# A change to a kernel

A Trainium2 kernel in Tile. Each change is traced through the code before it is run; then its result is given, and at the end why.

## The inputs

The reference program's inputs, by name, type and shape:

~~~text
x: float32 [2, 128, 64, 64]
L0_conv_embed_w: float32 [128, 128]
L0_conv_embed_b: float32 [128]
L0_conv_outc_w: float32 [128, 128]
L0_conv_outc_b: float32 [128]
L0_conv_ln_g: float32 [2, 128]
L0_conv_ln_b: float32 [2, 128]
L0_conv_in_w: float32 [2, 512, 128]
L0_conv_conv_w: float32 [2, 256, 1, 4]
L0_conv_conv_b: float32 [2, 256]
L0_conv_xproj_w: float32 [2, 40, 256]
L0_conv_dtproj_w: float32 [2, 256, 8]
L0_conv_dtproj_b: float32 [2, 256]
L0_conv_A_log: float32 [2, 256, 16]
L0_conv_ssm_D: float32 [2, 256]
L0_conv_mout_w: float32 [2, 128, 256]
L0_conv_ffn_w1: float32 [2, 512, 128]
L0_conv_ffn_b1: float32 [2, 512]
L0_conv_ffn_w2: float32 [2, 128, 512]
L0_conv_ffn_b2: float32 [2, 128]
L1_conv_Wq: float32 [128, 128, 3, 3]
L1_conv_bq: float32 [128]
L1_conv_Wk: float32 [128, 128, 3, 3]
L1_conv_bk: float32 [128]
L1_conv_Wv: float32 [128, 128, 3, 3]
L1_conv_bv: float32 [128]
L1_conv_Wo: float32 [128, 128, 1, 1]
L1_conv_bo: float32 [128]
L2_conv_wq: float32 [128, 128]
L2_conv_bq: float32 [128]
L2_conv_wk: float32 [128, 128]
L2_conv_bk: float32 [128]
L2_conv_wv: float32 [128, 128]
L2_conv_bv: float32 [128]
L2_conv_gamma: float32 [1]
L3_conv_conv_w: float32 [4, 128, 128, 3, 3]
L3_conv_conv_b: float32 [4, 128]
L3_conv_attn_in_w: float32 [384, 128]
L3_conv_attn_in_b: float32 [384]
L3_conv_attn_out_w: float32 [128, 128]
L3_conv_attn_out_b: float32 [128]
L3_conv_ln_g: float32 [128]
L3_conv_ln_b: float32 [128]
L3_conv_fus_w: float32 [128, 512]
L3_conv_fus_b: float32 [128]
~~~

## The kernel

This version passes the check below. Parts that the changes do not touch are left out, as marked.

~~~python
from contextlib import ExitStack
import concourse.bass as bass
from concourse import mybir
from concourse._compat import with_exitstack
F32 = mybir.dt.float32
AF = mybir.ActivationFunctionType
ALU = mybir.AluOpType
AX = mybir.AxisListType
PSUM = bass.MemoryType.PSUM
ACT = mybir.EngineType.Activation
B, C, H, W = 2, 128, 64, 64
N = H * W
P = 128
CH = 512
NCH = N // CH
RPC = CH // W
NL = 2
DS = 16
DI = 2 * C
NJ = DI // P
R = (C + 15) // 16
NX = R + 2 * DS
KC = 4
NH = 8
HD = C // NH
SCALES = (1, 2, 4, 8)
NS = len(SCALES)
LN_EPS = 1e-5
EXP_LN_SET = "natural_log_exp_and_others"
K_ID, K_CM, K_HS, K_VS, K_ONE = 0, 128, 256, 512, 528
NK = 656
_VEC = [("embed_b", 1), ("outc_b", 1)]
# ... lines 33 to 41 left out
VEC, NV = {}, 0
# ... lines 43 to 45 left out
WL_IN, WL_XP, WL_MO, WL_W1, WL_W2 = 0, 512, 592, 848, 1360
NWL = 1872
WS_O, WS_Q, WS_K, WS_V, WS_IN, WS_OUT, WS_FUS = 0, 128, 256, 384, 512, 896, 1024
NWS = 1536
@with_exitstack
def tile_conv_seq(ctx: ExitStack, tc, x, consts, vecs, wemb, wlay, wconv, wdt, wqkv, wsmall, wms, out):
    nc = tc.nc
    kp = ctx.enter_context(tc.tile_pool(name="const", bufs=1))
    kc = kp.tile([P, NK], F32, name="kc")
    vec = kp.tile([P, NV], F32, name="vec")
    we = kp.tile([P, 2, C], F32, name="we")
    ws = kp.tile([P, NWS], F32, name="ws")
    xt = kp.tile([P, B, H + 2, W + 2], F32, name="xt")
    nc.sync.dma_start(kc, consts)
    nc.sync.dma_start(vec, vecs)
    nc.sync.dma_start(we, wemb)
    def xv(b, c):
        return xt[:, b, 1 + c * RPC : 1 + (c + 1) * RPC, 1 : W + 1]
    def rows(ap):
        return ap.rearrange("p (h w) -> p h w", w=W)
    for b in range(B):
# ... lines 67 to 73 left out
    cm = kc[:, K_CM : K_CM + P]
    ones = kc[:, K_ONE : K_ONE + P]
    def v1(name, i=0):
        return vec[:, VEC[name] + i : VEC[name] + i + 1]
    def pick(row, k, m=P):
        return ident[:k, row : row + 1].to_broadcast([k, m])
    def layer_norm(n, src, centred, dst, g, beta, sp, mm, mmtag, stat, stattag):
        var = stat.tile([8, CH], F32, name="var", tag=stattag)
        for i in range(n):
            pc = mm.tile([P, CH], F32, name="pc", tag=mmtag)
            nc.tensor.matmul(pc, lhsT=cm, rhs=src(i), start=True, stop=True)
            nc.vector.tensor_copy(centred(i), pc)
            sq = sp.tile([P, CH], F32, name="sq", tag="sq", bufs=2)
            nc.scalar.activation(sq, pc, AF.Square)
            at = K_VS + 8 - i
            nc.tensor.matmul(var[:n], lhsT=kc[:, at : at + n], rhs=sq, start=(i == 0), stop=(i == n - 1))
        ve = sp.tile([8, CH], F32, name="ve", tag="ve", bufs=1)
        nc.vector.tensor_scalar(ve[:n], var[:n], LN_EPS, None, ALU.add)
        rs = sp.tile([8, CH], F32, name="rs", tag="rs", bufs=1)
        nc.scalar.activation(rs[:n], ve[:n], AF.Ln)
        nc.scalar.activation(rs[:n], rs[:n], AF.Exp, scale=-0.5)
        nt = sp.tile([8, CH], F32, name="nt", tag="sq", bufs=2)
        nc.vector.tensor_tensor(nt[:n], rs[:n], rs[:n], ALU.mult)
        nc.vector.tensor_tensor(nt[:n], nt[:n], ve[:n], ALU.mult)
        nc.vector.tensor_scalar(nt[:n], nt[:n], -0.5, 1.5, ALU.mult, ALU.add)
        nc.vector.tensor_tensor(rs[:n], rs[:n], nt[:n], ALU.mult)
        for i in range(n):
            pr = mm.tile([P, CH], F32, name="pr", tag=mmtag)
            nc.tensor.matmul(pr, lhsT=pick(i, n), rhs=rs[:n], start=True, stop=True)
            nc.vector.scalar_tensor_tensor(dst(i), centred(i), g, pr, ALU.mult, ALU.mult)
            nc.vector.tensor_scalar(dst(i), dst(i), beta, None, ALU.add)
    with ExitStack() as s, tc.manual_schedule(engines={ACT}):
        wp = s.enter_context(tc.tile_pool(name="l0w", bufs=1))
        sp = s.enter_context(tc.tile_pool(name="l0s", bufs=1))
        mm = s.enter_context(tc.tile_pool(name="l0mm", bufs=2, space=PSUM))
        bc = s.enter_context(tc.tile_pool(name="l0bc", bufs=2, space=PSUM))
        dap = s.enter_context(tc.tile_pool(name="l0da", bufs=3, space=PSUM))
        yp = s.enter_context(tc.tile_pool(name="l0y", bufs=1, space=PSUM))
        sel = wp.tile([P, 32], F32, name="sel")
        nc.vector.tensor_reduce(sel, ident.rearrange("p (q m) -> p m q", q=4), AX.X, ALU.add)
        fsel = wp.tile([P, 4, 4, 32], F32, name="fsel")
        for g in range(4):
            nc.vector.tensor_copy(fsel[:, g], ident[:, 32 * g : 32 * g + 32].unsqueeze(1).to_broadcast([P, 4, 32]))
        bsel = wp.tile([NX, 2 * DS, 32], F32, name="bsel")
        nc.vector.tensor_copy(bsel, ident[:NX, R:NX].unsqueeze(2).to_broadcast([NX, 2 * DS, 32]))
        def four(g):
            return fsel[:, g].rearrange("p q d -> p (q d)")
        def rep(at):
            return bsel[:, at : at + 4].rearrange("p q d -> p (q d)")
        nc.scalar.preload_act_table_set(EXP_LN_SET)
        wl, wu, wd, am = [], [], [], []
        for l in range(NL):
            w = wp.tile([P, NWL], F32, name=f"wl{l}")
            nc.sync.dma_start(w, wlay[l])
            cw = sp.tile([P, KC, DI], F32, name="cw", tag="h", bufs=6)
            nc.sync.dma_start(cw.rearrange("p k d -> p (k d)"), wconv[l : l + 1, :].to_broadcast([P, KC * DI]))
            d = wp.tile([R, DI], F32, name=f"wd{l}")
            nc.sync.dma_start(d, wdt[l])
            u = wp.tile([P, KC, DI], F32, name=f"wu{l}")
            for k in range(KC):
                nc.vector.tensor_tensor(u[:, k, :], w[:, WL_IN : WL_IN + DI], cw[:, k, :], ALU.mult)
            an = wp.tile([P, NJ * DS], F32, name=f"an{l}")
            nc.scalar.activation(an, vec[:, VEC[f"A_log{l}"] : VEC[f"A_log{l}"] + NJ * DS], AF.Exp)
            nc.vector.tensor_scalar(an, an, -1.0, None, ALU.mult)
            a = wp.tile([P, NJ, 4, 4], F32, name=f"am{l}")
            for g in range(4):
                pa = mm.tile([P, NJ, DS], F32, name="pa", tag="mm")
# ... lines 141 to 147 left out
        for b in range(B):
            def tv(c, b=b):
                return xv(b, c)
            for c in range(NCH):
                pe = mm.tile([P, CH], F32, name="pe", tag="mm")
                nc.tensor.matmul(pe, lhsT=we[:, 0, :], rhs=tv(c), start=True, stop=True)
                nc.scalar.activation(tv(c), rows(pe), AF.Identity, bias=v1("embed_b"))
            for l in range(NL):
                w, u_w, d_w, a_l = wl[l], wu[l], wd[l], am[l]
                g, beta = v1(f"ln_g{l}"), v1(f"ln_b{l}")
                xn = sp.tile([P, KC - 1 + N], F32, name="xn", tag="xn")
                nc.gpsimd.memset(xn[:, : KC - 1], 0.0)
                def xc(c, xn=xn):
                    return xn[:, KC - 1 + c * CH : KC - 1 + (c + 1) * CH]
                layer_norm(NCH, tv, xc, xc, g, beta, sp, bc, "bc", mm, "mm")
                carry = sp.tile([P, NJ, 4, 4], F32, name="carry", tag="carry", bufs=2)
                nc.gpsimd.memset(carry, 0.0)
                us, zs, dts, dtus, bcs = {}, {}, {}, {}, {}
                def project(c):
                    us[c] = sp.tile([P, NJ, CH], F32, name="u", tag="u", bufs=2)
                    zs[c] = sp.tile([P, NJ, CH], F32, name="z", tag="z", bufs=2)
                    for j in range(NJ):
                        pu = mm.tile([P, CH], F32, name="pu", tag="mm")
                        for k in range(KC):
                            nc.tensor.matmul(
                                pu, lhsT=u_w[:, k, j * P : (j + 1) * P], rhs=xn[:, c * CH + k : c * CH + k + CH],
                                start=(k == 0), stop=(k == KC - 1),
                            )
                        nc.scalar.activation(us[c][:, j, :], pu, AF.Silu, bias=v1(f"conv_b{l}", j))
                        pz = mm.tile([P, CH], F32, name="pz", tag="mm")
                        at = WL_IN + DI + j * P
                        nc.tensor.matmul(pz, lhsT=w[:, at : at + P], rhs=xc(c), start=True, stop=True)
                        nc.scalar.activation(zs[c][:, j, :], pz, AF.Silu)
                    nc.scalar.preload_act_table_set(EXP_LN_SET)
                def prepare(c):
                    pd = mm.tile([NX, CH], F32, name="pd", tag="mm")
                    for j in range(NJ):
                        at = WL_XP + j * NX
                        nc.tensor.matmul(pd, lhsT=w[:, at : at + NX], rhs=us[c][:, j, :], start=(j == 0), stop=(j == NJ - 1))
                    dbl = sp.tile([NX, CH], F32, name="dbl", tag="dbl", bufs=2)
                    nc.scalar.copy(dbl, pd)
                    bcs[c] = dbl
                    dt = dts[c] = sp.tile([P, NJ, CH], F32, name="dt", tag="dt", bufs=2)
                    dtu = dtus[c] = sp.tile([P, NJ, CH], F32, name="dtu", tag="dtu", bufs=2)
                    e = sp.tile([P, NJ, CH], F32, name="e", tag="e")
                    w1 = sp.tile([P, NJ, CH], F32, name="w1", tag="w1")
                    for j in range(NJ):
                        pt = mm.tile([P, CH], F32, name="pt", tag="mm")
                        nc.tensor.matmul(pt, lhsT=d_w[:, j * P : (j + 1) * P], rhs=dbl[:R], start=True, stop=True)
                        nc.scalar.activation(e[:, j, :], pt, AF.Abs, bias=v1(f"dt_b{l}", j))
                        nc.vector.tensor_scalar(dt[:, j, :], pt, v1(f"dt_b{l}", j), 0.0, ALU.add, ALU.max)
                    nc.scalar.activation(e, e, AF.Exp, scale=-1.0)
                    nc.vector.tensor_scalar(w1, e, 1.0, None, ALU.add)
                    nc.vector.scalar_tensor_tensor(e, w1, 1.0, e, ALU.subtract, ALU.subtract)
                    nc.vector.tensor_tensor(dt, dt, e, ALU.subtract)
                    nc.scalar.activation(w1, w1, AF.Ln)
                    nc.vector.tensor_tensor(dt, dt, w1, ALU.add)
                    nc.vector.tensor_tensor(dtu, dt, us[c], ALU.mult)
                def spread_bc(c):
                    dbl = bcs.pop(c)
                    for i, name in enumerate(("bb", "cb")):
                        o = sp.tile([P, 4, CH], F32, name=name, tag=name)
                        for m in range(4):
                            pb = mm.tile([P, CH], F32, name="pb", tag="mm")
                            nc.tensor.matmul(pb, lhsT=rep(i * DS + 4 * m), rhs=dbl, start=True, stop=True)
                            nc.scalar.copy(o[:, m, :], pb)
                        bcs[c, i] = o
                def scan(c, between):
                    dt, dtu, bb, cb = dts.pop(c), dtus.pop(c), bcs.pop((c, 0)), bcs.pop((c, 1))
                    u, z = us.pop(c), zs.pop(c)
                    for j in range(NJ):
                        py = yp.tile([P, CH], F32, name="py", tag="y")
                        hs = []
                        for g in range(4):
                            pdt = bc.tile([P, CH], F32, name="pdt", tag="bc")
                            nc.tensor.matmul(pdt, lhsT=four(g), rhs=dt[:, j, :], start=True, stop=True)
                            pdu = bc.tile([P, CH], F32, name="pdu", tag="bc")
                            nc.tensor.matmul(pdu, lhsT=four(g), rhs=dtu[:, j, :], start=True, stop=True)
                            h = sp.tile([P, 4, CH], F32, name="h", tag="h", bufs=6)
                            hs.append(h)
                            nc.vector.tensor_tensor(h, bb, pdu.unsqueeze(1).to_broadcast([P, 4, CH]), ALU.mult)
                            for m in range(4):
                                da = dap.tile([P, CH], F32, name="da", tag="da")
                                nc.scalar.activation(da, pdt, AF.Exp, scale=a_l[:, j, g, m : m + 1])
                                nc.vector.tensor_tensor_scan(h[:, m, :], da, h[:, m, :], carry[:, j, g, m : m + 1], ALU.mult, ALU.add)
                            nc.gpsimd.tensor_copy(carry[:, j, g, :].unsqueeze(2), h[:, :, CH - 1 : CH])
                            nc.gpsimd.tensor_tensor(h, h, cb, ALU.mult)
                            between(4 * j + g)
                        for m in range(4):
                            for g in range(4):
                                nc.tensor.matmul(
                                    py[32 * g : 32 * g + 32, :], lhsT=sel, rhs=hs[g][:, m, :], start=(m == 0), stop=(m == 3),
                                    tile_position=(0, 32 * g),
                                )
                        nc.vector.scalar_tensor_tensor(u[:, j, :], u[:, j, :], v1(f"ssm_D{l}", j), py, ALU.mult, ALU.add)
                    nc.gpsimd.tensor_tensor(z, z, u, ALU.mult)
                    po = mm.tile([P, CH], F32, name="po", tag="mm")
                    for j in range(NJ):
                        at = WL_MO + j * P
                        nc.tensor.matmul(po, lhsT=w[:, at : at + P], rhs=z[:, j, :], start=(j == 0), stop=(j == NJ - 1))
                    nc.vector.tensor_tensor(tv(c), tv(c), rows(po), ALU.add)
                project(0)
                prepare(0)
                spread_bc(0)
                for c in range(NCH):
                    def between(i, c=c):
                        if c + 1 < NCH and i == 2:
                            project(c + 1)
                        if c + 1 < NCH and i == 4:
                            prepare(c + 1)
                    scan(c, between)
                    if c + 1 < NCH:
                        spread_bc(c + 1)
                x2 = sp.tile([P, KC - 1 + N], F32, name="x2", tag="xn")
                def x2v(c, x2=x2):
                    return x2[:, KC - 1 + c * CH : KC - 1 + (c + 1) * CH]
                layer_norm(NCH, tv, x2v, x2v, g, beta, sp, bc, "bc", mm, "mm")
                for c in range(NCH):
                    hid = [sp.tile([P, 2, CH], F32, name=f"hid{i}", tag="uz"[i], bufs=2) for i in range(2)]
                    for f in range(4):
                        ph = dap.tile([P, CH], F32, name="ph", tag="da")
                        at = WL_W1 + f * P
                        nc.tensor.matmul(ph, lhsT=w[:, at : at + P], rhs=x2v(c), start=True, stop=True)
                        nc.scalar.activation(hid[f // 2][:, f % 2, :], ph, AF.Gelu, bias=v1(f"ffn_b1{l}", f))
                    pf = mm.tile([P, CH], F32, name="pf", tag="mm")
                    for f in range(4):
                        at = WL_W2 + f * P
                        nc.tensor.matmul(pf, lhsT=w[:, at : at + P], rhs=hid[f // 2][:, f % 2, :], start=(f == 0), stop=(f == 3))
                    nc.vector.scalar_tensor_tensor(tv(c), rows(pf), v1(f"ffn_b2{l}"), tv(c), ALU.add, ALU.add)
                nc.scalar.preload_act_table_set(EXP_LN_SET)
            for c in range(NCH):
                xr = sp.tile([P, CH], F32, name="xr", tag="e" if c % 2 else "w1")
                nc.sync.dma_start(xr, x[b, :, c * RPC : (c + 1) * RPC, :].rearrange("c h w -> c (h w)"))
                po = mm.tile([P, CH], F32, name="po2", tag="mm")
                nc.tensor.matmul(po, lhsT=we[:, 1, :], rhs=tv(c), start=True, stop=True)
                nc.vector.scalar_tensor_tensor(tv(c), rows(po), v1("outc_b"), rows(xr), ALU.add, ALU.add)
    wbig = ctx.enter_context(tc.tile_pool(name="wbig", bufs=1))
    wq = wbig.tile([P, 3, 9, C], F32, name="wq", tag="wbig")
    nc.sync.dma_start(wq, wqkv)
    nc.sync.dma_start(ws, wsmall)
    QG = 256
    with ExitStack() as s:
        sp = s.enter_context(tc.tile_pool(name="ats", bufs=1))
        pss = s.enter_context(tc.tile_pool(name="atps", bufs=2, space=PSUM))
        pst = s.enter_context(tc.tile_pool(name="atpt", bufs=2, space=PSUM))
        psa = s.enter_context(tc.tile_pool(name="atpa", bufs=1, space=PSUM))
        psm = s.enter_context(tc.tile_pool(name="atpm", bufs=1, space=PSUM))
        def attention(b, project, biases, scale, finish):
            q = sp.tile([P, N], F32, name="q", tag="q")
            k = sp.tile([P, N], F32, name="k", tag="k")
            vt = sp.tile([P, N // P, C], F32, name="vt", tag="vt")
            for which in (1, 2, 0):
                for c2 in range(NCH // 2):
                    pp = pss.tile([P, 2, CH], F32, name="pp", tag="s")
# ... lines 302 to 307 left out
                    vs = sp.tile([P, 2, CH], F32, name="vs", tag="vs", bufs=1)
                    nc.scalar.activation(vs, pp, AF.Identity, bias=biases[which])
                    for i in range(2):
                        pt = pst.tile([P, 4, P], F32, name="pvt", tag="t")
# ... lines 312 to 315 left out
            for grp in range(N // QG):
                pts = [sp.tile([P, 4, QG], F32, name="pt", tag="pt", bufs=10) for _ in range(NCH)]
                rec = sp.tile([P, 2], F32, name="rec", tag="rec", bufs=2)
                for it in range(QG // P):
                    qa = grp * QG + it * P
                    sc = sp.tile([P, N], F32, name="sc", tag="sc", bufs=3)
                    mx = sp.tile([P, NCH // 2], F32, name="mx", tag="mx", bufs=3)
                    for c2 in range(NCH // 2):
                        pq = pss.tile([P, 2, CH], F32, name="pq", tag="s")
# ... lines 325 to 329 left out
                    nm = sp.tile([P, 1], F32, name="nm", tag="nm", bufs=3)
                    nc.vector.tensor_reduce(nm, mx, AX.X, ALU.max)
                    nc.vector.tensor_scalar(nm, nm, -scale, None, ALU.mult)
                    sm = sp.tile([P, 1], F32, name="sm", tag="sm", bufs=3)
                    nc.scalar.activation(sc, sc, AF.Exp, bias=nm, scale=scale, accum_out=sm)
                    nc.vector.reciprocal(rec[:, it : it + 1], sm)
                    for c in range(NCH):
                        pt = pst.tile([P, 4, P], F32, name="ptt", tag="t")
# ... lines 338 to 341 left out
                po = psa.tile([P, QG], F32, name="po", tag="acc")
                for jt in range(N // P):
                    nc.tensor.matmul(po, lhsT=vt[:, jt, :], rhs=pts[jt // 4][:, jt % 4, :], start=(jt == 0), stop=(jt == N // P - 1))
                pr = psm.tile([P, QG], F32, name="pr", tag="m")
                for it in range(QG // P):
                    dg = sp.tile([P, P], F32, name="dg", tag="dg", bufs=2)
                    nc.vector.tensor_scalar(dg, ident, rec[:, it : it + 1], None, ALU.mult)
                    nc.tensor.matmul(pr[:, it * P : (it + 1) * P], lhsT=ones, rhs=dg, start=True, stop=True)
                rb = sp.tile([P, QG], F32, name="rb", tag="rb", bufs=2)
                nc.scalar.copy(rb, pr)
                on = sp.tile([P, QG], F32, name="on", tag="on", bufs=2)
                nc.vector.tensor_tensor(on, po, rb, ALU.mult)
                finish(grp, on)
        def xg(b, grp):
            r = QG // W
            return xt[:, b, 1 + grp * r : 1 + (grp + 1) * r, 1 : W + 1]
        for b in range(B):
            def project(which, c, ps, b=b):
                for tap in range(9):
                    dy, dx = divmod(tap, 3)
                    rhs = xt[:, b, c * RPC + dy : (c + 1) * RPC + dy, dx : dx + W]
                    nc.tensor.matmul(ps, lhsT=wq[:, which, tap, :], rhs=rhs, start=(tap == 0), stop=(tap == 8))
            def finish(grp, on, b=b):
                p2 = psm.tile([P, QG], F32, name="p2", tag="m")
                nc.tensor.matmul(p2, lhsT=ws[:, WS_O : WS_O + C], rhs=on, start=True, stop=True)
                nc.vector.scalar_tensor_tensor(xg(b, grp), rows(p2), v1("bo1"), xg(b, grp), ALU.add, ALU.add)
            attention(b, project, [v1("bq1"), v1("bk1"), v1("bv1")], float(C) ** -0.5, finish)
        wm = wbig.tile([P, NS, 9, C], F32, name="wm", tag="wbig")
        nc.sync.dma_start(wm, wms)
        for b in range(B):
            def project(which, c, ps, b=b):
                at = WS_Q + which * C
                nc.tensor.matmul(ps, lhsT=ws[:, at : at + C], rhs=xv(b, c), start=True, stop=True)
            def finish(grp, on, b=b):
                nc.vector.scalar_tensor_tensor(xg(b, grp), rows(on), v1("gamma"), xg(b, grp), ALU.mult, ALU.add)
            attention(b, project, [v1("bq2"), v1("bk2"), v1("bv2")], 1.0, finish)
    with ExitStack() as s:
        sp = s.enter_context(tc.tile_pool(name="mss", bufs=1))
        mm = s.enter_context(tc.tile_pool(name="msmm", bufs=3, space=PSUM))
        st = s.enter_context(tc.tile_pool(name="msst", bufs=1, space=PSUM))
        pbp = s.enter_context(tc.tile_pool(name="mspb", bufs=2, space=PSUM))
        pac = s.enter_context(tc.tile_pool(name="mspa", bufs=2, space=PSUM))
        spread = sp.tile([P, NS, NS, P], F32, name="spread")
# ... lines 385 to 389 left out
        for b in range(B):
            up, dif = {}, {}
            prev, off, cnt = xt[:, b], 1, 1
            for si in range(1, NS):
                sc_ = SCALES[si]
                hh = H // sc_
                t1 = sp.tile([P, 2 * hh, hh], F32, name=f"t1_{si}", tag="prod", bufs=2)
                sm = sp.tile([P, hh, hh], F32, name=f"sm_{si}", tag=f"sum{si}")
# ... lines 398 to 400 left out
                xs = sp.tile([P, hh + 2, hh + 2], F32, name=f"xs_{si}", tag=f"xs{si}")
# ... lines 402 to 404 left out
                fl = sp.tile([P, hh, hh], F32, name=f"fl_{si}", tag="res")
                rn = min(hh, CH // hh)
                for r0 in range(0, hh, rn):
                    pc = mm.tile([P, CH], F32, name="pcs", tag="mm")
# ... lines 409 to 418 left out
                df = sp.tile([P, hh - 1, hh], F32, name=f"df_{si}", tag="prod", bufs=2)
                nc.vector.tensor_tensor(df, fl[:, 1:, :], fl[:, : hh - 1, :], ALU.subtract)
                ru = up[si] = sp.tile([P, H, hh], F32, name=f"ru_{si}", tag=f"ru{si}")
# ... lines 422 to 428 left out
                dc = dif[si] = sp.tile([P, H, hh - 1], F32, name=f"dc_{si}", tag=f"dc{si}")
                nc.vector.tensor_tensor(dc, ru[:, :, 1:], ru[:, :, : hh - 1], ALU.subtract)
            def features(c):
                f = sp.tile([P, NS, CH], F32, name="f", tag="f", bufs=2)
                pf = mm.tile([P, CH], F32, name="pf0", tag="mm")
# ... lines 434 to 451 left out
                for m in range(3):
                    o = sp.tile([P, NS, CH], F32, name=f"qkv{m}", tag=f"qkv{m}", bufs=2 if m == 2 else 1)
                    for si in range(NS):
                        pq = mm.tile([P, CH], F32, name="pqkv", tag="mm")
# ... lines 456 to 460 left out
            def mix(c, f, qkv):
                q, k, v = qkv
                psc = pac.tile([P, CH], F32, name="psc", tag="acc")
                for si in range(NS):
                    pr = sp.tile([P, NS, CH], F32, name="prod", tag="prod", bufs=2)
# ... lines 466 to 472 left out
                ssb = sp.tile([P, CH], F32, name="ssb", tag="sq", bufs=2)
                nc.scalar.copy(ssb, psc)
                pt = mm.tile([P, CH], F32, name="pst", tag="mm")
# ... lines 476 to 479 left out
                mx = sp.tile([P, g4], F32, name="mx4", tag="mx4")
                nc.vector.tensor_reduce(mx, ptv, AX.X, ALU.max)
                ex = sp.tile([P, g4, NS], F32, name="ex", tag="ex")
                nc.vector.tensor_tensor(ex, ptv, mx.unsqueeze(2).to_broadcast([P, g4, NS]), ALU.subtract)
                nc.scalar.activation(ex, ex, AF.Exp, scale=float(HD) ** -0.5)
                sm = sp.tile([P, g4], F32, name="sm4", tag="sm4")
# ... lines 486 to 489 left out
                pb = mm.tile([P, CH], F32, name="ptb", tag="mm")
                for a in range(4):
                    nc.tensor.transpose(pb[:, a * P : (a + 1) * P], exf[:, a * P : (a + 1) * P], ident)
                at_ = sp.tile([P, CH], F32, name="at", tag="at")
                nc.scalar.copy(at_, pb)
                res = sp.tile([P, NS, CH], F32, name="res", tag="res", bufs=1)
                for si in range(NS):
                    po = pac.tile([P, CH], F32, name="po3", tag="acc")
                    for ti in range(NS):
                        pw = pbp.tile([P, CH], F32, name="pw", tag="pb")
                        nc.tensor.matmul(pw, lhsT=spread[:, si, ti, :], rhs=at_, start=True, stop=True)
                        ov = sp.tile([P, CH], F32, name="ov", tag="ov", bufs=3)
# ... lines 502 to 504 left out
                def rv(i):
                    return res[:, i, :]
                layer_norm(NS, rv, rv, rv, v1("ln_g3"), v1("ln_b3"), sp, mm, "mm", st, "stat")
                pf = pac.tile([P, CH], F32, name="pfus", tag="acc")
# ... lines 509 to 511 left out
                ot = sp.tile([P, CH], F32, name="ot", tag="ot", bufs=2)
# ... lines 513 to 522 left out
    def cols(a):
        a = a.reshape(-1, P, *a.shape[1:])
        return np.moveaxis(a, 1, 0).reshape(P, -1)
# ... lines 526 to 528 left out
        for name, key in (
            ("ln_g", "ln_g"), ("ln_b", "ln_b"), ("conv_b", "conv_b"), ("dt_b", "dtproj_b"), ("ssm_D", "ssm_D"),
            ("ffn_b1", "ffn_b1"), ("ffn_b2", "ffn_b2"), ("A_log", "A_log"),
        ):
# ... lines 533 to 569 left out
_ORDER = ["x", "consts", "vecs", "wemb", "wlay", "wconv", "wdt", "wqkv", "wsmall", "wms"]
def kernel(**inputs):
# ... lines 572 to 578 left out
    for name in _ORDER:
        a = np.ascontiguousarray(laid[name])
        arrays[f"in_{name}"] = a
        args.append(nc.dram_tensor(f"in_{name}", a.shape, mybir.dt.from_np(a.dtype), kind="ExternalInput").ap())
    args.append(nc.dram_tensor("out_0", (B, C, H, W), F32, kind="ExternalOutput").ap())
# ... lines 584 to 588 left out
~~~

## The check

Each version is built for the chip and then run in the instruction-level simulator with its race detector on. The run must end, and the outputs must be finite and agree with the reference within bounds. A version can fail by a data race, a semaphore race, a deadlock, NaN or inf, wrong values, a read of memory that it has not written, or a refusal by the build. The simulator fills memory that was never written with NaN and refuses most reads of bytes that still belong to an earlier tile. Tile gives a tile its slot at its first write; tiles of one tag take their slots in the order in which the code first writes them, while other ready work may be reordered; a deadlock over slots is found when the kernel is built.

## Change 1, to the kernel above

~~~diff
--- before.py
+++ after.py
@@ -26,6 +26,7 @@
 SCALES = (1, 2, 4, 8)
 NS = len(SCALES)
 LN_EPS = 1e-5
+BCB = 2
 EXP_LN_SET = "natural_log_exp_and_others"
 K_ID, K_CM, K_HS, K_VS, K_ONE = 0, 128, 256, 512, 528
 NK = 656
@@ -102,12 +103,12 @@
             nc.tensor.matmul(pr, lhsT=pick(i, n), rhs=rs[:n], start=True, stop=True)
             nc.vector.scalar_tensor_tensor(dst(i), centred(i), g, pr, ALU.mult, ALU.mult)
             nc.vector.tensor_scalar(dst(i), dst(i), beta, None, ALU.add)
-    with ExitStack() as s, tc.manual_schedule(engines={ACT}):
+    with ExitStack() as s, tc.manual_schedule():
         wp = s.enter_context(tc.tile_pool(name="l0w", bufs=1))
         sp = s.enter_context(tc.tile_pool(name="l0s", bufs=1))
         mm = s.enter_context(tc.tile_pool(name="l0mm", bufs=2, space=PSUM))
-        bc = s.enter_context(tc.tile_pool(name="l0bc", bufs=2, space=PSUM))
-        dap = s.enter_context(tc.tile_pool(name="l0da", bufs=3, space=PSUM))
+        bc = s.enter_context(tc.tile_pool(name="l0bc", bufs=3, space=PSUM))
+        dap = s.enter_context(tc.tile_pool(name="l0da", bufs=2, space=PSUM))
         yp = s.enter_context(tc.tile_pool(name="l0y", bufs=1, space=PSUM))
         sel = wp.tile([P, 32], F32, name="sel")
         nc.vector.tensor_reduce(sel, ident.rearrange("p (q m) -> p m q", q=4), AX.X, ALU.add)
@@ -125,7 +126,7 @@
         for l in range(NL):
             w = wp.tile([P, NWL], F32, name=f"wl{l}")
             nc.sync.dma_start(w, wlay[l])
-            cw = sp.tile([P, KC, DI], F32, name="cw", tag="h", bufs=6)
+            cw = sp.tile([P, KC, DI], F32, name="cw", tag="h", bufs=5)
             nc.sync.dma_start(cw.rearrange("p k d -> p (k d)"), wconv[l : l + 1, :].to_broadcast([P, KC * DI]))
             d = wp.tile([R, DI], F32, name=f"wd{l}")
             nc.sync.dma_start(d, wdt[l])
@@ -145,142 +146,298 @@
             wl.append(w), wu.append(u), wd.append(d), am.append(a)
         for c in range(NCH):
             nc.sync.dma_start(xv(1, c), x[1, :, c * RPC : (c + 1) * RPC, :])
-        for b in range(B):
-            def tv(c, b=b):
-                return xv(b, c)
-            for c in range(NCH):
-                pe = mm.tile([P, CH], F32, name="pe", tag="mm")
-                nc.tensor.matmul(pe, lhsT=we[:, 0, :], rhs=tv(c), start=True, stop=True)
-                nc.scalar.activation(tv(c), rows(pe), AF.Identity, bias=v1("embed_b"))
-            for l in range(NL):
-                w, u_w, d_w, a_l = wl[l], wu[l], wd[l], am[l]
-                g, beta = v1(f"ln_g{l}"), v1(f"ln_b{l}")
-                xn = sp.tile([P, KC - 1 + N], F32, name="xn", tag="xn")
-                nc.gpsimd.memset(xn[:, : KC - 1], 0.0)
-                def xc(c, xn=xn):
-                    return xn[:, KC - 1 + c * CH : KC - 1 + (c + 1) * CH]
-                layer_norm(NCH, tv, xc, xc, g, beta, sp, bc, "bc", mm, "mm")
-                carry = sp.tile([P, NJ, 4, 4], F32, name="carry", tag="carry", bufs=2)
-                nc.gpsimd.memset(carry, 0.0)
-                us, zs, dts, dtus, bcs = {}, {}, {}, {}, {}
-                def project(c):
-                    us[c] = sp.tile([P, NJ, CH], F32, name="u", tag="u", bufs=2)
-                    zs[c] = sp.tile([P, NJ, CH], F32, name="z", tag="z", bufs=2)
-                    for j in range(NJ):
-                        pu = mm.tile([P, CH], F32, name="pu", tag="mm")
-                        for k in range(KC):
-                            nc.tensor.matmul(
-                                pu, lhsT=u_w[:, k, j * P : (j + 1) * P], rhs=xn[:, c * CH + k : c * CH + k + CH],
-                                start=(k == 0), stop=(k == KC - 1),
-                            )
-                        nc.scalar.activation(us[c][:, j, :], pu, AF.Silu, bias=v1(f"conv_b{l}", j))
-                        pz = mm.tile([P, CH], F32, name="pz", tag="mm")
-                        at = WL_IN + DI + j * P
-                        nc.tensor.matmul(pz, lhsT=w[:, at : at + P], rhs=xc(c), start=True, stop=True)
-                        nc.scalar.activation(zs[c][:, j, :], pz, AF.Silu)
-                    nc.scalar.preload_act_table_set(EXP_LN_SET)
-                def prepare(c):
-                    pd = mm.tile([NX, CH], F32, name="pd", tag="mm")
-                    for j in range(NJ):
-                        at = WL_XP + j * NX
-                        nc.tensor.matmul(pd, lhsT=w[:, at : at + NX], rhs=us[c][:, j, :], start=(j == 0), stop=(j == NJ - 1))
-                    dbl = sp.tile([NX, CH], F32, name="dbl", tag="dbl", bufs=2)
-                    nc.scalar.copy(dbl, pd)
-                    bcs[c] = dbl
-                    dt = dts[c] = sp.tile([P, NJ, CH], F32, name="dt", tag="dt", bufs=2)
-                    dtu = dtus[c] = sp.tile([P, NJ, CH], F32, name="dtu", tag="dtu", bufs=2)
-                    e = sp.tile([P, NJ, CH], F32, name="e", tag="e")
-                    w1 = sp.tile([P, NJ, CH], F32, name="w1", tag="w1")
-                    for j in range(NJ):
-                        pt = mm.tile([P, CH], F32, name="pt", tag="mm")
-                        nc.tensor.matmul(pt, lhsT=d_w[:, j * P : (j + 1) * P], rhs=dbl[:R], start=True, stop=True)
-                        nc.scalar.activation(e[:, j, :], pt, AF.Abs, bias=v1(f"dt_b{l}", j))
-                        nc.vector.tensor_scalar(dt[:, j, :], pt, v1(f"dt_b{l}", j), 0.0, ALU.add, ALU.max)
-                    nc.scalar.activation(e, e, AF.Exp, scale=-1.0)
-                    nc.vector.tensor_scalar(w1, e, 1.0, None, ALU.add)
-                    nc.vector.scalar_tensor_tensor(e, w1, 1.0, e, ALU.subtract, ALU.subtract)
-                    nc.vector.tensor_tensor(dt, dt, e, ALU.subtract)
-                    nc.scalar.activation(w1, w1, AF.Ln)
-                    nc.vector.tensor_tensor(dt, dt, w1, ALU.add)
-                    nc.vector.tensor_tensor(dtu, dt, us[c], ALU.mult)
-                def spread_bc(c):
-                    dbl = bcs.pop(c)
-                    for i, name in enumerate(("bb", "cb")):
-                        o = sp.tile([P, 4, CH], F32, name=name, tag=name)
-                        for m in range(4):
-                            pb = mm.tile([P, CH], F32, name="pb", tag="mm")
-                            nc.tensor.matmul(pb, lhsT=rep(i * DS + 4 * m), rhs=dbl, start=True, stop=True)
-                            nc.scalar.copy(o[:, m, :], pb)
-                        bcs[c, i] = o
-                def scan(c, between):
-                    dt, dtu, bb, cb = dts.pop(c), dtus.pop(c), bcs.pop((c, 0)), bcs.pop((c, 1))
-                    u, z = us.pop(c), zs.pop(c)
-                    for j in range(NJ):
-                        py = yp.tile([P, CH], F32, name="py", tag="y")
-                        hs = []
-                        for g in range(4):
-                            pdt = bc.tile([P, CH], F32, name="pdt", tag="bc")
-                            nc.tensor.matmul(pdt, lhsT=four(g), rhs=dt[:, j, :], start=True, stop=True)
-                            pdu = bc.tile([P, CH], F32, name="pdu", tag="bc")
-                            nc.tensor.matmul(pdu, lhsT=four(g), rhs=dtu[:, j, :], start=True, stop=True)
-                            h = sp.tile([P, 4, CH], F32, name="h", tag="h", bufs=6)
-                            hs.append(h)
-                            nc.vector.tensor_tensor(h, bb, pdu.unsqueeze(1).to_broadcast([P, 4, CH]), ALU.mult)
-                            for m in range(4):
-                                da = dap.tile([P, CH], F32, name="da", tag="da")
-                                nc.scalar.activation(da, pdt, AF.Exp, scale=a_l[:, j, g, m : m + 1])
-                                nc.vector.tensor_tensor_scan(h[:, m, :], da, h[:, m, :], carry[:, j, g, m : m + 1], ALU.mult, ALU.add)
-                            nc.gpsimd.tensor_copy(carry[:, j, g, :].unsqueeze(2), h[:, :, CH - 1 : CH])
-                            nc.gpsimd.tensor_tensor(h, h, cb, ALU.mult)
-                            between(4 * j + g)
-                        for m in range(4):
-                            for g in range(4):
-                                nc.tensor.matmul(
-                                    py[32 * g : 32 * g + 32, :], lhsT=sel, rhs=hs[g][:, m, :], start=(m == 0), stop=(m == 3),
-                                    tile_position=(0, 32 * g),
-                                )
-                        nc.vector.scalar_tensor_tensor(u[:, j, :], u[:, j, :], v1(f"ssm_D{l}", j), py, ALU.mult, ALU.add)
-                    nc.gpsimd.tensor_tensor(z, z, u, ALU.mult)
-                    po = mm.tile([P, CH], F32, name="po", tag="mm")
-                    for j in range(NJ):
-                        at = WL_MO + j * P
-                        nc.tensor.matmul(po, lhsT=w[:, at : at + P], rhs=z[:, j, :], start=(j == 0), stop=(j == NJ - 1))
-                    nc.vector.tensor_tensor(tv(c), tv(c), rows(po), ALU.add)
-                project(0)
-                prepare(0)
-                spread_bc(0)
-                for c in range(NCH):
-                    def between(i, c=c):
-                        if c + 1 < NCH and i == 2:
-                            project(c + 1)
-                        if c + 1 < NCH and i == 4:
-                            prepare(c + 1)
-                    scan(c, between)
-                    if c + 1 < NCH:
-                        spread_bc(c + 1)
-                x2 = sp.tile([P, KC - 1 + N], F32, name="x2", tag="xn")
-                def x2v(c, x2=x2):
-                    return x2[:, KC - 1 + c * CH : KC - 1 + (c + 1) * CH]
-                layer_norm(NCH, tv, x2v, x2v, g, beta, sp, bc, "bc", mm, "mm")
-                for c in range(NCH):
-                    hid = [sp.tile([P, 2, CH], F32, name=f"hid{i}", tag="uz"[i], bufs=2) for i in range(2)]
-                    for f in range(4):
-                        ph = dap.tile([P, CH], F32, name="ph", tag="da")
-                        at = WL_W1 + f * P
-                        nc.tensor.matmul(ph, lhsT=w[:, at : at + P], rhs=x2v(c), start=True, stop=True)
-                        nc.scalar.activation(hid[f // 2][:, f % 2, :], ph, AF.Gelu, bias=v1(f"ffn_b1{l}", f))
-                    pf = mm.tile([P, CH], F32, name="pf", tag="mm")
-                    for f in range(4):
-                        at = WL_W2 + f * P
-                        nc.tensor.matmul(pf, lhsT=w[:, at : at + P], rhs=hid[f // 2][:, f % 2, :], start=(f == 0), stop=(f == 3))
-                    nc.vector.scalar_tensor_tensor(tv(c), rows(pf), v1(f"ffn_b2{l}"), tv(c), ALU.add, ALU.add)
-                nc.scalar.preload_act_table_set(EXP_LN_SET)
-            for c in range(NCH):
-                xr = sp.tile([P, CH], F32, name="xr", tag="e" if c % 2 else "w1")
+        items = [(b, l, c) for b in range(B) for l in range(NL) for c in range(NCH)]
+        NI, NST, NSL = len(items), 8, 32
+        st = [{} for _ in items]
+        carries = {}
+        prev_xn = [None]
+        def has(i):
+            return 0 <= i < NI
+        def vl(name, i, k=0):
+            return v1(f"{name}{items[i][1]}", k)
+        def tv(i):
+            b, _, c = items[i]
+            return xv(b, c)
+        def mmt(name, p=P):
+            return mm.tile([p, CH], F32, name=name, tag="mm")
+        def embed(i):
+            if items[i][1] == 0:
+                st[i]["pe"] = mmt("pe")
+                nc.tensor.matmul(st[i]["pe"], lhsT=we[:, 0, :], rhs=tv(i), start=True, stop=True)
+        def embed_out(i):
+            if items[i][1] == 0:
+                nc.scalar.activation(tv(i), rows(st[i].pop("pe")), AF.Identity, bias=v1("embed_b"))
+        def ln_centre(w, k, i):
+            pc = w["pc", k] = mmt("pc")
+            nc.tensor.matmul(pc, lhsT=cm, rhs=tv(i), start=True, stop=True)
+        def ln_square(w, k, i):
+            if "sq" not in w:
+                w["sq"] = sp.tile([P, 2, CH], F32, name="sq", tag="tmp", bufs=2)
+                w["cen"] = sp.tile([P, 2, CH], F32, name="cen", tag="cen")
+            pc = w.pop(("pc", k))
+            nc.scalar.activation(w["sq"][:, k, :], pc, AF.Square)
+            nc.scalar.copy(w["cen"][:, k, :], pc)
+        def ln_var(w, n):
+            var = w["var"] = mmt("var", 2)
+            for k in range(n):
+                at = K_VS + 8 - k
+                nc.tensor.matmul(var[:n], lhsT=kc[:, at : at + n], rhs=w["sq"][:, k, :], start=(k == 0), stop=(k == n - 1))
+        def ln_eps(w, n):
+            w["ve"] = sp.tile([2, CH], F32, name="ve", tag="ve")
+            nc.vector.tensor_scalar(w["ve"][:n], w.pop("var")[:n], LN_EPS, None, ALU.add)
+        def ln_rs(w, n):
+            w["rs"] = sp.tile([2, CH], F32, name="rs", tag="rs")
+            nc.scalar.activation(w["rs"][:n], w["ve"][:n], AF.Ln)
+            nc.scalar.activation(w["rs"][:n], w["rs"][:n], AF.Exp, scale=-0.5)
+        def ln_newton(w, n):
+            rs, ve = w["rs"][:n], w["ve"][:n]
+            nt = sp.tile([2, CH], F32, name="nt", tag="nt")
+            nc.gpsimd.tensor_tensor(nt[:n], rs, rs, ALU.mult)
+            nc.gpsimd.tensor_tensor(nt[:n], nt[:n], ve, ALU.mult)
+            nc.gpsimd.tensor_scalar(nt[:n], nt[:n], -0.5, 1.5, ALU.mult, ALU.add)
+            nc.gpsimd.tensor_tensor(rs, rs, nt[:n], ALU.mult)
+        def ln_spread(w, k, n):
+            w["pr", k] = mmt("pr")
+            nc.tensor.matmul(w["pr", k], lhsT=pick(k, n), rhs=w["rs"][:n], start=True, stop=True)
+        def ln_scale(w, k, i):
+            cen = w["cen"][:, k, :]
+            nc.vector.scalar_tensor_tensor(cen, cen, vl("ln_g", i), w.pop(("pr", k)), ALU.mult, ALU.mult)
+        def ln_shift(w, k, i, second):
+            if second:
+                dst = st[i]["x2"] = sp.tile([P, CH], F32, name="x2", tag="x2")
+            else:
+                xn = st[i]["xn"] = sp.tile([P, KC - 1 + CH], F32, name="xn", tag="xn", bufs=2)
+                if items[i][2] == 0:
+                    nc.gpsimd.memset(xn[:, : KC - 1], 0.0)
+                else:
+                    nc.gpsimd.tensor_copy(xn[:, : KC - 1], prev_xn[0][:, CH : CH + KC - 1])
+                prev_xn[0] = xn
+                dst = xn[:, KC - 1 :]
+            nc.scalar.activation(dst, w["cen"][:, k, :], AF.Identity, bias=vl("ln_b", i))
+        def pu_taps(i, j, ks):
+            w = st[i]
+            if ks[0] == 0:
+                if j == 0:
+                    w["u"] = sp.tile([P, NJ, CH], F32, name="u", tag="u", bufs=3)
+                w["pu"] = mmt("pu")
+            for k in ks:
+                nc.tensor.matmul(
+                    w["pu"], lhsT=wu[items[i][1]][:, k, j * P : (j + 1) * P], rhs=w["xn"][:, k : k + CH],
+                    start=(k == 0), stop=(k == KC - 1),
+                )
+        def pu_out(i, j):
+            nc.scalar.activation(st[i]["u"][:, j, :], st[i].pop("pu"), AF.Identity, bias=vl("conv_b", i, j))
+        def pz_mm(i, j):
+            if j == 0:
+                st[i]["z"] = sp.tile([P, NJ, CH], F32, name="z", tag="z", bufs=2)
+            at = WL_IN + DI + j * P
+            st[i]["pz"] = mmt("pz")
+            nc.tensor.matmul(st[i]["pz"], lhsT=wl[items[i][1]][:, at : at + P], rhs=st[i]["xn"][:, KC - 1 :], start=True, stop=True)
+        def pz_out(i, j):
+            nc.scalar.copy(st[i]["z"][:, j, :], st[i].pop("pz"))
+        def silu(i, n):
+            for o in [st[k][key] for k, key in ((n, "u"), (i, "z")) if has(k)]:
+                nc.scalar.activation(o, o, AF.Silu)
+            nc.scalar.preload_act_table_set(EXP_LN_SET)
+        def xproj(i):
+            w = st[i]
+            pd = w["pd"] = mmt("pd", NX)
+            for j in range(NJ):
+                at = WL_XP + j * NX
+                nc.tensor.matmul(pd, lhsT=wl[items[i][1]][:, at : at + NX], rhs=w["u"][:, j, :], start=(j == 0), stop=(j == NJ - 1))
+        def xproj_out(i):
+            st[i]["dbl"] = sp.tile([NX, CH], F32, name="dbl", tag="dbl")
+            nc.scalar.copy(st[i]["dbl"], st[i].pop("pd"))
+        def dtproj(i, j):
+            st[i]["pt", j] = mmt("pt")
+            nc.tensor.matmul(st[i]["pt", j], lhsT=wd[items[i][1]][:, j * P : (j + 1) * P], rhs=st[i]["dbl"][:R], start=True, stop=True)
+        def dt_abs(i, j):
+            w = st[i]
+            if j == 0:
+                w["e"] = sp.tile([P, NJ, CH], F32, name="e", tag="tmp", bufs=2)
+                w["dt"] = sp.tile([P, NJ, CH], F32, name="dt", tag="dt", bufs=2)
+            pt = w.pop(("pt", j))
+            nc.scalar.activation(w["e"][:, j, :], pt, AF.Abs, bias=vl("dt_b", i, j))
+            nc.vector.tensor_scalar(w["dt"][:, j, :], pt, vl("dt_b", i, j), 0.0, ALU.add, ALU.max)
+        def dt_exp(i):
+            w = st[i]
+            nc.scalar.activation(w["e"], w["e"], AF.Exp, scale=-1.0)
+        def dt_one(i):
+            w = st[i]
+            w["w1"] = sp.tile([P, NJ, CH], F32, name="w1", tag="tmp", bufs=2)
+            nc.scalar.activation(w["w1"], w["e"], AF.Identity, bias=one)
+        def dt_rest(i):
+            w = st[i]
+            nc.vector.scalar_tensor_tensor(w["e"], w["w1"], 1.0, w["e"], ALU.subtract, ALU.subtract)
+            nc.scalar.activation(w["w1"], w["w1"], AF.Ln)
+        def dt_sum(i):
+            w = st[i]
+            nc.vector.tensor_tensor(w["dt"], w["dt"], w["e"], ALU.subtract)
+        def dt_end(i):
+            w = st[i]
+            w["dtu"] = sp.tile([P, NJ, CH], F32, name="dtu", tag="dtu")
+            nc.gpsimd.tensor_tensor(w["dt"], w["dt"], w["w1"], ALU.add)
+            nc.gpsimd.tensor_tensor(w["dtu"], w["dt"], w["u"], ALU.mult)
+        def bc_mm(i, q, m):
+            w = st[i]
+            if m == 0:
+                w["bc", q] = sp.tile([P, 4, CH], F32, name=("bb", "cb")[q], tag=("bb", "cb")[q], bufs=BCB)
+            w["pb"] = mmt("pb")
+            nc.tensor.matmul(w["pb"], lhsT=rep(q * DS + 4 * m), rhs=w["dbl"], start=True, stop=True)
+            nc.scalar.copy(w["bc", q][:, m, :], w.pop("pb"))
+        def spread_dt(g):
+            i, s_ = divmod(g, NST)
+            pdt = st[i]["pdt", s_] = bc.tile([P, CH], F32, name="pdt", tag="bc")
+            nc.tensor.matmul(pdt, lhsT=four(s_ % 4), rhs=st[i]["dt"][:, s_ // 4, :], start=True, stop=True)
+        def spread_dtu(g):
+            i, s_ = divmod(g, NST)
+            pdu = st[i]["pdu", s_] = bc.tile([P, CH], F32, name="pdu", tag="bc")
+            nc.tensor.matmul(pdu, lhsT=four(s_ % 4), rhs=st[i]["dtu"][:, s_ // 4, :], start=True, stop=True)
+        def times_b(g):
+            i, s_ = divmod(g, NST)
+            h = st[i]["h", s_] = sp.tile([P, 4, CH], F32, name="h", tag="h", bufs=5)
+            pdu = st[i].pop(("pdu", s_))
+            nc.vector.tensor_tensor(h, st[i]["bc", 0], pdu.unsqueeze(1).to_broadcast([P, 4, CH]), ALU.mult)
+        def decay(t):
+            g, m = divmod(t, 4)
+            i, s_ = divmod(g, NST)
+            j, gg = divmod(s_, 4)
+            da = st[i]["da", s_, m] = dap.tile([P, CH], F32, name="da", tag="da")
+            nc.scalar.activation(da, st[i]["pdt", s_], AF.Exp, scale=am[items[i][1]][:, j, gg, m : m + 1])
+        def scan(t):
+            g, m = divmod(t, 4)
+            i, s_ = divmod(g, NST)
+            j, gg = divmod(s_, 4)
+            b, l, c = items[i]
+            if (b, l) not in carries:
+                carries[b, l] = sp.tile([P, NJ, 4, 4], F32, name="carry", tag="carry", bufs=2)
+                nc.gpsimd.memset(carries[b, l], 0.0)
+            h, da = st[i]["h", s_], st[i].pop(("da", s_, m))
+            nc.vector.tensor_tensor_scan(h[:, m, :], da, h[:, m, :], carries[b, l][:, j, gg, m : m + 1], ALU.mult, ALU.add)
+            if m == 3:
+                nc.gpsimd.tensor_copy(carries[b, l][:, j, gg, :].unsqueeze(2), h[:, :, CH - 1 : CH])
+                nc.gpsimd.tensor_tensor(h, h, st[i]["bc", 1], ALU.mult)
+        def y_pair(g):
+            i, s_ = divmod(g, NST)
+            j, gg = divmod(s_, 4)
+            if gg == 0:
+                st[i]["py", j] = yp.tile([P, CH], F32, name="py", tag="y")
+            py = st[i]["py", j]
+            for m in range(4):
+                for k in range(2):
+                    r = 32 * (gg + k)
+                    nc.tensor.matmul(
+                        py[r : r + 32, :], lhsT=sel, rhs=st[i]["h", s_ + k][:, m, :], start=(m == 0), stop=(m == 3),
+                        tile_position=(0, r),
+                    )
+        def y_out(i, j):
+            u = st[i]["u"][:, j, :]
+            nc.vector.scalar_tensor_tensor(u, u, vl("ssm_D", i, j), st[i].pop(("py", j)), ALU.mult, ALU.add)
+        def gate(i):
+            nc.gpsimd.tensor_tensor(st[i]["z"], st[i]["z"], st[i]["u"], ALU.mult)
+        def mix_out(i):
+            po = st[i]["po"] = mmt("po")
+            for j in range(NJ):
+                at = WL_MO + j * P
+                nc.tensor.matmul(po, lhsT=wl[items[i][1]][:, at : at + P], rhs=st[i]["z"][:, j, :], start=(j == 0), stop=(j == NJ - 1))
+        def mix_add(i):
+            nc.vector.tensor_tensor(tv(i), tv(i), rows(st[i].pop("po")), ALU.add)
+        def ffn_up(i, f):
+            w = st[i]
+            if f == 0:
+                w["hid"] = sp.tile([P, 4, CH], F32, name="hid", tag="h", bufs=5)
+            ph = mmt("ph")
+            at = WL_W1 + f * P
+            nc.tensor.matmul(ph, lhsT=wl[items[i][1]][:, at : at + P], rhs=w["x2"], start=True, stop=True)
+            nc.scalar.activation(w["hid"][:, f, :], ph, AF.Identity, bias=vl("ffn_b1", i, f))
+        def gelu(i):
+            nc.scalar.activation(st[i]["hid"], st[i]["hid"], AF.Gelu)
+            nc.scalar.preload_act_table_set(EXP_LN_SET)
+        def ffn_down(i, fs):
+            if fs[0] == 0:
+                st[i]["pf"] = mmt("pf")
+            for f in fs:
+                at = WL_W2 + f * P
+                nc.tensor.matmul(st[i]["pf"], lhsT=wl[items[i][1]][:, at : at + P], rhs=st[i]["hid"][:, f, :], start=(f == 0), stop=(f == 3))
+        def ffn_add(i):
+            b, l, c = items[i]
+            if l == NL - 1:
+                xr = st[i]["xr"] = sp.tile([P, CH], F32, name="xr", tag="xr")
                 nc.sync.dma_start(xr, x[b, :, c * RPC : (c + 1) * RPC, :].rearrange("c h w -> c (h w)"))
-                po = mm.tile([P, CH], F32, name="po2", tag="mm")
-                nc.tensor.matmul(po, lhsT=we[:, 1, :], rhs=tv(c), start=True, stop=True)
-                nc.vector.scalar_tensor_tensor(tv(c), rows(po), v1("outc_b"), rows(xr), ALU.add, ALU.add)
+            nc.vector.scalar_tensor_tensor(tv(i), rows(st[i].pop("pf")), vl("ffn_b2", i), tv(i), ALU.add, ALU.add)
+        def out_mm(i):
+            if items[i][1] == NL - 1:
+                st[i]["po"] = mmt("po2")
+                nc.tensor.matmul(st[i]["po"], lhsT=we[:, 1, :], rhs=tv(i), start=True, stop=True)
+        def out_add(i):
+            if items[i][1] == NL - 1:
+                nc.vector.scalar_tensor_tensor(tv(i), rows(st[i].pop("po")), v1("outc_b"), rows(st[i].pop("xr")), ALU.add, ALU.add)
+            st[i].clear()
+        def background(i):
+            todo = [[] for _ in range(NSL)]
+            def at(t, f, *a):
+                todo[t].append((f, a))
+            n, p, q, r = i + 1, i - 1, i - 2, i + 2
+            if has(q):
+                at(3, gelu, q)
+                at(6, ffn_down, q, (0, 1)), at(7, ffn_down, q, (2, 3)), at(9, ffn_add, q)
+                at(11, out_mm, q), at(12, out_add, q)
+            if has(p):
+                at(6, y_out, p, 1), at(6, gate, p)
+                at(8, mix_out, p), at(10, mix_add, p)
+            if has(n):
+                at(0, pu_taps, n, 0, (0, 1)), at(1, pu_taps, n, 0, (2, 3)), at(2, pu_out, n, 0)
+                at(3, pu_taps, n, 1, (0, 1)), at(4, pu_taps, n, 1, (2, 3)), at(5, pu_out, n, 1)
+                at(14, xproj, n), at(15, xproj_out, n)
+                at(16, dtproj, n, 0), at(17, dt_abs, n, 0), at(17, dtproj, n, 1), at(18, dt_abs, n, 1)
+                at(19, dt_exp, n), at(20, dt_one, n), at(21, dt_rest, n), at(22, dt_sum, n), at(22, dt_end, n)
+                for m in range(4):
+                    at(22 + m, bc_mm, n, 0, m)
+                    at(26 + m, bc_mm, n, 1, m)
+            if has(i):
+                at(1, pz_mm, i, 0), at(3, pz_out, i, 0)
+                at(5, pz_mm, i, 1), at(6, pz_out, i, 1)
+            if has(i) or has(n):
+                at(11, silu, i, n)
+            pair = [(k, second) for k, second in ((p, True), (r, False)) if has(k)]
+            if has(r):
+                at(10, embed, r), at(11, embed_out, r)
+            w, m = {}, len(pair)
+            for k, (it, second) in enumerate(pair):
+                at(12 + k, ln_centre, w, k, it)
+                at(13 + k, ln_square, w, k, it)
+                at(27, ln_spread, w, k, m), at(28, ln_scale, w, k, it)
+                at(29, ln_shift, w, k, it, second)
+            if pair:
+                at(15, ln_var, w, m), at(16, ln_eps, w, m), at(18, ln_rs, w, m), at(19, ln_newton, w, m)
+            if has(p):
+                for f in range(4):
+                    at(30 + f // 2, ffn_up, p, f)
+            if has(i):
+                at(23, y_out, i, 0)
+            return todo
+        one = wp.tile([P, 1], F32, name="one")
+        nc.gpsimd.memset(one, 1.0)
+        NG, NT = NI * NST, NI * NSL
+        for i in range(-2, NI + 2):
+            todo = background(i)
+            for t_ in range(NSL):
+                t = i * NSL + t_
+                g, m = divmod(t, 4)
+                if m == 0 and 0 <= g + 1 < NG:
+                    spread_dt(g + 1)
+                if m == 2 and 0 <= g + 1 < NG:
+                    spread_dtu(g + 1)
+                if m == 0 and g % 2 == 1 and 0 <= g - 3 < NG:
+                    y_pair(g - 3)
+                if 0 <= t + 2 < NT:
+                    decay(t + 2)
+                if 0 <= t < NT:
+                    scan(t)
+                if m == 3 and 0 <= g + 1 < NG:
+                    times_b(g + 1)
+                for f, a in todo[t_]:
+                    f(*a)
     wbig = ctx.enter_context(tc.tile_pool(name="wbig", bufs=1))
     wq = wbig.tile([P, 3, 9, C], F32, name="wq", tag="wbig")
     nc.sync.dma_start(wq, wqkv)
~~~

### Trace

1. Hunks in order.
 - `BCB = 2` sets the slots of tags `bb` and `cb`.
 - `tc.manual_schedule()` drops the ACT-only set. PSUM becomes mm 2, bc 3, da 2, y 1, which is 8 banks.
 - `cw` shares tag `h`, now 5 slots.
 - The layer loops become one software pipeline over `NI` = 32 items of `NSL` = 32 steps. It runs blocks i = -2..33 with q=i-2, p=i-1, n=i+1, r=i+2. New tags are tmp, cen, nt, x2 and xr; xn becomes [P, 515].

2. Is the order of slots on tag mm (2 banks) sound in a full middle block?
 - t0 pu0; t1 pz0; t2 pu0 is read; t3 pu1, then pz0 is read; t5 pu1 is read, then pz1.
 - t6 pf, then pz1 is read; t8 po (with pf); t9 pf is read; t10 po is read, then pe; t11 po2, then pe is read; t12 po2 is read, then pc0.
 - t13 `ln_square` 0 comes before `ln_centre` 1. t14 pd with pc1, then pc1 is read. t15 pd is read, then var. t16 pt0, then var is read. t17 pt0 is read, then pt1.
 - Never more than two are live up to here.

3. t27 and t28 differ: `at(27, ln_spread, w, k, m)` has no `+ k`, so pr0 and pr1 are both live after t27. At t28 `bc_mm(n, 1, 2)` stands before both `ln_scale`. Its pb matmul waits for a slot that VectorE frees later in the code. Is that a cycle?
 - `ln_scale` needs pr0 (TensorE, t27) and VectorE's earlier work, `scan(28)`, whose da was asked for at t26. Neither needs pb.
 - The ACT copy of pb sits behind `decay(30)`, which needs `scan(28)` only. VectorE advances, pr0 is freed, pb is written. With order kept per engine, as the old `engines={ACT}` argument suggests, this closes.

4. Tag da has 2 slots, and `decay(t + 2)` is written before `scan(t)`. At step t the live tiles are da(t) and da(t+1), so ACT waits for `scan(t)` on VectorE. That scan needs da(t), h and carry, plus VectorE work issued earlier. All of it rests on ACT, TensorE or GpSimd work written before `decay(t + 2)`. No cycle at t=0 (decay(0) and decay(1) come from t=-2 and -1), nor at the last trip, where `t + 2 < NT` stops.

5. Tag dtu has one slot. `dt_end(n)` at t22 writes dtu(n) while dtu(i) is read until `spread_dtu` of s=7, at g=6, m=2, which is t26. GpSimd therefore stalls until TensorE reaches t26. Does TensorE need anything from GpSimd in between?
 - t24 `spread_dt` needs dt(i), finished in block i-1. `y_pair(2)` was at t20 and the next comes at t28.
 - pdu7 needs one of three bc banks: pdu6 is freed by `times_b` at t23, after `scan(23)` and before `scan(24)`.
 - Should `scan(24)` be held by the carry copy of t23, ACT stops at `decay(26)`. The pb matmuls of t24 and t25 still find the two mm banks, so TensorE reaches t26. The stall ends.

6. Tag h, 5 slots, `hid` included. At t28 `y_pair` frees s=4,5, leaving h6 and h7. t30 adds hid, t31 h0, t3 of the next block h1: five. t4 has g=1, so `y_pair(g - 3)` frees h6 and h7; t7 adds h2, and `ffn_down` reads hid for the last time. Peak 5, no sixth.

7. Other rings.
 - u, 3 slots: u(n) starts at t2 while u(i) and u(i-1) live until `gate(p)` at t6; three.
 - z, 2 slots: z(i) at t3 beside z(p), read until t8.
 - xn, 2 slots: xn(r) at t29, when xn(i) was last read by `pz_mm` at t5.
 - bb: `times_b` of s=7 ends bb(i) at t27, so bb(n) at t22 is the second. cb(i) is read until t31, and cb(n) at t26 is the second.
 - tmp: sq ends at t15, e begins t17, w1 at t20; both end at t22.
 - py: j=0 is read at t23, j=1 starts at t28 and is read at t6. dt: dt(n) at t17 beside dt(i), read until t24.

8. Is anything read before it is written? `xn[:, : KC - 1]` gets a memset at c=0, otherwise columns 512..514 of the previous xn, its last three. ACT writes the rest. `one` is set before the loop. With one member in `pair`, `sq` and `cen` are read only at k=0. For i=-1, dt(0) ends at t22, pdt(0) is written at t28, decay(0) at t30 and h(0) at t31. Each precedes its reader.

9. Are the values those of before? l=1 of a chunk reads `tv` at block r-2, and `ffn_add` of item r-8 ran at block r-6. The second norm of p reads `tv` at t12, after `mix_add` at t10. `var` uses columns 520-k with width n, so row k holds the variance of member k. The softplus is still max(x,0) - ((w1-1)-e) + ln(w1). Carry keeps one tile per (b, l), and chunks run in order.

10. Accumulation in py: `start=(m == 0)` on each 32-row range. The Trainium skill's PSUM page says `first_mm` clears a bank only in the quadrants written, so the second pair leaves rows 0 to 63 alone. pu split over two steps keeps its own bank.

11. Engine rules. GpSimd writes dt, dtu, z, h, carry, the first columns of xn, `one` and the small rs/nt tiles, all SBUF; the PSUM readers (`ln_eps`, `ln_scale`, `dt_abs`, the adds) are on VectorE or ACT. Each VectorE instruction has at most one PSUM tensor input. Silu and Gelu are followed by the preload of the exp/ln set.

12. Space, bytes per partition.
 - New sp pool: h 40960, bb+cb 32768, u 12288, z 8192, dt 8192, tmp 8192, dtu 4096, cen 4096, ve/rs/nt 6144, xn 4120, x2, dbl and xr 6144, carry 256; 135448.
 - Old sp pool: h 49152, xn 16396, u, z, dt, dtu 32768, bb+cb 16384, sq 4096, e+w1 8192, ve+rs 4096, dbl 4096, carry 256; 135436.
 - The growth is 12 bytes plus 4 for `one`, or about 64 with 32-byte padding.
 - const is near 45088 (vec estimated at 448, since its list is partly left out) and l0w near 32032, padded. The sum is about 212608, against the about 208 KiB that the Trainium skill's SBUF page gives as usable. A few hundred bytes remain; the estimate of vec would have to be far off to exceed it.

13. Weighing. No step yields a fault. The riskiest accesses are the forward slot waits: da with two slots, pb at t28, dtu at t22. Each is released by work on another engine that does not depend on the waiter: `scan(t)`, `ln_scale` and `spread_dtu` close them. The remaining doubts are a stricter meaning of `manual_schedule()`, which would give a deadlock, and the thin space margin. The forecast is that it passes.

Verdict before the run: it passes the check (chance of passing: 73 in 100).

### Result

The version passed the check. It also gave the right result on a Trainium2 chip.

## Why change 1 passed

A near version deadlocked:

~~~text
DeadlockException: Deadlock detected!
Tile xr_4011 (needed by I-4012, InstDMACopy from kernel.py::365) is waiting for a slot of tag 'xr' (without tag= or offset=, a tile's tag is its name) of pool 'l0s' (bufs=1); all of that tag's slots are held by xr_3677.
Tile pb_302 (needed by I-303, InstMatmult from kernel.py::285) is waiting for a slot of tag 'mm' of pool 'l0mm' (bufs=2); all of that tag's slots are held by pb_292, pb_299.
Tile w1_287 (needed by I-288, InstActivation from kernel.py::267) is waiting for a slot of tag 'tmp' of pool 'l0s' (bufs=2); all of that tag's slots are held by cen_256, e_272.
[cut]
~~~

From that version to this one (the hunks that bear on the fault; 7 others are left out):

~~~diff
--- before.py
+++ after.py
@@ -174,5 +174,5 @@
             if "sq" not in w:
                 w["sq"] = sp.tile([P, 2, CH], F32, name="sq", tag="tmp", bufs=2)
-                w["cen"] = sp.tile([P, 2, CH], F32, name="cen", tag="tmp", bufs=2)
+                w["cen"] = sp.tile([P, 2, CH], F32, name="cen", tag="cen")
             pc = w.pop(("pc", k))
             nc.scalar.activation(w["sq"][:, k, :], pc, AF.Square)
@@ -380,28 +381,26 @@
             if has(q):
                 at(3, gelu, q)
-                at(5, ffn_down, q, (0, 1))
-                at(6, ffn_down, q, (2, 3))
-                at(8, ffn_add, q)
-                at(10, out_mm, q)
-                at(13, out_add, q)
+                at(6, ffn_down, q, (0, 1)), at(7, ffn_down, q, (2, 3)), at(9, ffn_add, q)
+                at(11, out_mm, q), at(12, out_add, q)
+            if has(p):
+                at(6, y_out, p, 1), at(6, gate, p)
+                at(8, mix_out, p), at(10, mix_add, p)
             if has(n):
                 at(0, pu_taps, n, 0, (0, 1)), at(1, pu_taps, n, 0, (2, 3)), at(2, pu_out, n, 0)
-                at(2, pz_mm, n, 0), at(3, pz_out, n, 0)
-                at(4, pu_taps, n, 1, (0, 1)), at(5, pu_taps, n, 1, (2, 3)), at(6, pu_out, n, 1)
-                at(7, pz_mm, n, 1), at(8, pz_out, n, 1)
-                at(11, silu, n)
+                at(3, pu_taps, n, 1, (0, 1)), at(4, pu_taps, n, 1, (2, 3)), at(5, pu_out, n, 1)
                 at(14, xproj, n), at(15, xproj_out, n)
-                at(16, dtproj, n, 0), at(16, dtproj, n, 1)
-                at(18, dt_abs, n, 0), at(18, dt_abs, n, 1)
-                at(20, dt_exp, n), at(21, dt_one, n), at(22, dt_rest, n), at(23, dt_sum, n), at(23, dt_end, n)
+                at(16, dtproj, n, 0), at(17, dt_abs, n, 0), at(17, dtproj, n, 1), at(18, dt_abs, n, 1)
+                at(19, dt_exp, n), at(20, dt_one, n), at(21, dt_rest, n), at(22, dt_sum, n), at(22, dt_end, n)
                 for m in range(4):
                     at(22 + m, bc_mm, n, 0, m)
                     at(26 + m, bc_mm, n, 1, m)
-            if has(p):
-                at(6, y_out, p, 1), at(6, gate, p)
-                at(9, mix_out, p), at(11, mix_add, p)
+            if has(i):
+                at(1, pz_mm, i, 0), at(3, pz_out, i, 0)
+                at(5, pz_mm, i, 1), at(6, pz_out, i, 1)
+            if has(i) or has(n):
+                at(11, silu, i, n)
             pair = [(k, second) for k, second in ((p, True), (r, False)) if has(k)]
             if has(r):
-                at(9, embed, r), at(10, embed_out, r)
+                at(10, embed, r), at(11, embed_out, r)
             w, m = {}, len(pair)
             for k, (it, second) in enumerate(pair):
~~~

The place most easily broken is the two-slot tag `tmp`. In a block `sq` is written at step 13 and last read by `ln_var` at 15. `e` starts with `dt_abs` at 17, `w1` with `dt_one` at 20, and both end at 22. `cen` is also written at 13, but `ln_shift` on ScalarE reads it at 29. The line `w["cen"] = sp.tile([P, 2, CH], F32, name="cen", tag="cen")` keeps it out of that ring, so `w1` takes the second slot.

The near version gave `cen` the tag `tmp`. `e` took the slot of `sq`, and the message shows the rest: `w1_287` waits while the slots are held by `cen_256, e_272`. `e` is freed only after `dt_rest` and `dt_sum`, which follow `w1`. `cen` is freed at `ln_shift`, later in ScalarE's order than the `dt_one` that waits. Nothing can move.

The `mm` line of the message follows: the copies that free `pb_292` and `pb_299` stand behind `dt_one` on ScalarE. The `xr` line is likely a consequence too, since `out_add` is never reached. The rule, from the code and the message: where `manual_schedule` fixes an engine's order, a tile must not wait for a slot that only a later instruction on the waiting engine frees. The other edits were not run apart from this one.

The trace in hindsight. The forecast was right. One sentence of step 4 is too wide: the `carry` memset of each (b, l) is written inside `scan(t)`, after `decay(t + 2)`, not before it. It is GpSimd work that does not wait for that decay, so the conclusion of no cycle stands. Step 7 decided the critical ring: `tmp` holds `sq`, then `e` and `w1`, with the times recounted as 13 to 15, 17 to 22 and 20 to 22. It did not walk `cen`, whose single slot runs from 13 to 29 and is free again before the next block's 13; step 13 named `da`, `pb` and `dtu` as riskiest, not the ring that broke nearby. Step 3 leaned on a reading of `manual_schedule`, and step 12 estimated `vec` from a list partly left out. The result settles both doubts for this version: the build found no cycle and the space sufficed.

To carry over. When a software pipeline puts several tiles on one tag, list each tile's first write and last reader, and check that no tile waits for a slot whose last reader comes later on the same in-order engine; one long-lived tile such as `cen` among short ones is enough to block it.
